# A change to a kernel

A Trainium2 kernel in raw Bass. Each change is traced through the code before it is run; then its result is given, and at the end why.

## The inputs

From the reference program:

~~~python
kernel_name = 'mk_adaln_d1_jaxref_r4_d2d41f'
~~~

The reference program's inputs, by name, type and shape:

~~~text
L0_attn_X: float32 [4, 512, 512]
L0_attn_W_in: float32 [512, 1536]
L0_attn_b_in: float32 [1536]
L0_attn_W_out: float32 [512, 512]
L0_attn_b_out: float32 [512]
L0_attn_gamma: float32 [512]
L0_attn_beta: float32 [512]
L0_ffn_W_up: float32 [512, 512]
L0_ffn_W_down: float32 [512, 512]
L0_ffn_W_gate: float32 [8, 512]
L0_ffn_W_expert: float32 [512, 512]
L0_c: float32 [4, 512]
L0_wmod: float32 [512, 3072]
~~~

## The kernel

This version passes the check below. Parts that the changes do not touch are left out, as marked.

~~~python
import concourse.bass as bass
from concourse import mybir
from contextlib import ExitStack
P = 128
B, S, D = 4, 512, 512
NT = S // P
NC = D // P
ROT = D // 4
NE = 8
NCOMP = 6
EPS = 1e-5
MIN_GATE = 0.25
IDENTITY_WEIGHT = 0.5
COL_GAMMA, COL_BETA, COL_BQ, COL_C, COL_WG = 0, NC, 2 * NC, 3 * NC, 3 * NC + NC * B
# ... lines 15 to 25 stand in the diff
SMALL_BANK = 7
def build(nc, X, cols, ident, rot, w, wmod, brow, out):
# ... lines 28 to 33 left out
    x_batch = X.rearrange("b (t p) d -> b p t d", p=P)
    out_batch = out.rearrange("b (t p) d -> b p t d", p=P)
    ROW_CA, ROW_SA, ROW_GA, ROW_GB = range(4)
    mod_rows = nc.dram_tensor("mod_rows", (4, B, D), f32, kind="Internal").ap()
    ctx = ExitStack()
    with ctx:
        def sb(name, shape, dt=f32):
            return ctx.enter_context(nc.sbuf_tensor(name, shape, dt))
        def sem(name):
            return ctx.enter_context(nc.semaphore(name))
        w_hi = sb("w_hi", [P, 4, NC, D], f32r)
        w_lo = sb("w_lo", [P, 4, NC, D], f32r)
        wg_r = sb("wg_r", [P, NC, 2 * NE], f32r)
        stage = sb("stage", [P, 2, NC * D])
        t_hi = sb("t_hi", [P, 2, NC, S], f32r)
        t_lo = sb("t_lo", [P, 2, NC, S], f32r)
        g_hi = sb("g_hi", [P, NC, S], f32r)
        g_lo = sb("g_lo", [P, NC, S], f32r)
        xs = sb("xs", [P, B * NT * D])
        hb = sb("hb", [P, 2, NT, D])
        z = sb("z", [P, NT, D])
        ca_bc = sb("ca_bc", [P, D])
        sa_bc = sb("sa_bc", [P, D])
        gate_bc = sb("gate_bc", [P, B * D])
        bkv_bc = sb("bkv_bc", [P, 2, D])
        bo_bc = sb("bo_bc", [P, D])
        rot_sb = sb("rot_sb", [P, NT, 2 * ROT])
        v_sb = sb("v_sb", [P, 2, D])
        es = v_sb
        prod = sb("prod", [P, D + 2 * ROT])
# ... lines 64 to 72 stand in the diff
        xnm = sb("xnm", [P, NT])
        fold = cross[:].rearrange("p (i r) -> p i r", i=2)
# ... lines 75 to 82 stand in the diff
        xmn = sb("xmn", [P, NT])
        xss = sb("xss", [P, NT])
        xst = sb("xst", [P, NT, 6])
        xmv = sb("xmv", [P, NT, 2])
        xve = sb("xve", [P, NT])
        xrs = sb("xrs", [P, NT])
# ... lines 89 to 97 left out
        xjunk = sb("xjunk", [P, D], mybir.dt.bfloat16)
        a_col = sb("a_col", [P, NC])
# ... lines 100 to 105 stand in the diff
        tex = sb("tex", [P, NT, 2])
        tsum = sb("tsum", [P, NT])
        trec = sb("trec", [P, NT])
        trw = sb("trw", [P, NT, 2])
        rsum = sb("rsum", [P, NT])
        ps = ctx.enter_context(nc.psum_tensor("ps", [P, 8, 512], f32))
# ... lines 112 to 117 stand in the diff
        wkv_in = [[sem(f"wkv_in{k}{i}") for i in range(2)] for k in range(NC)]
        w_in = [sem(f"w_in{i}") for i in range(7)]
        row_out = sem("row_out")
        ca_in = sem("ca_in")
        ga_in = sem("ga_in")
        gb_in = [sem(f"gb_in{b}") for b in range(B)]
        cst = sem("cst")
        c_exp = sem("c_exp")
        c_steps = sem("c_steps")
# ... lines 127 to 132 stand in the diff
        wlo_q = sem("wlo_q")
        wlo_k, wlo_v = sem("wlo_k"), sem("wlo_v")
# ... lines 135 to 141 stand in the diff
        bc_ps = sem("bc_ps")
        afold = sem("afold")
        xst_s, xmv_s, xve_s, xrs_s = (sem(n) for n in ("xst_s", "xmv_s", "xve_s", "xrs_s"))
        xnm_s = sem("xnm_s")
        xn_s = sem("xn_s")
        scaled0_s = sem("scaled0_s")
        scaled_s = sem("scaled_s")
        h1_s = sem("h1_s")
        hst_s, hmv_s, hve_s, hrs_s, hnm_s = (sem(n) for n in ("hst_s", "hmv_s", "hve_s", "hrs_s", "hnm_s"))
        z_s = sem("z_s")
        t_ps, t_full, t_his, t_los = (sem(n) for n in ("t_ps", "t_full", "t_his", "t_los"))
# ... lines 153 to 172 left out
        def wait(eng, s, v):
            if v > 0:
                eng.wait_ge(s, v)
        def tok(b, t):
            return slice((b * NT + t) * D, (b * NT + t + 1) * D)
        def x_slot(b):
            return xs[:, b * NT * D:(b + 1) * NT * D]
        def h_row_of(g, t):
            return hb[:, g % 2, t, :]
# ... lines 182 to 189 left out
            return None
        N_CONST = 3 * 16
# ... lines 192 to 229 stand in the diff
                sp.dma_start(ca_bc[:], mod_rows[ROW_CA, b:b + 1, :].to_broadcast([P, D])).then_inc(ca_in, 16)
                sp.dma_start(sa_bc[:], mod_rows[ROW_SA, b:b + 1, :].to_broadcast([P, D])).then_inc(ca_in, 16)
            def load_gate_b(b):
                sp.wait_ge(x2_dve, b * 2 + 2)
                sp.wait_ge(x2_pool, b * 2 + 2)
# ... lines 235 to 253 stand in the diff
            load_modulation(2)
            load_modulation(3)
# ... lines 256 to 258 left out
            sp.dma_start(w_raw[6], w[6]).then_inc(w_in[6], 16)
            load_gate_b(B - 1)
            for i in range((B - 1) * NT):
                sp.wait_ge(out_s, i + 1)
                sp.dma_start(out_rows[i], xs[:, i * D:(i + 1) * D]).then_inc(out_dma, 16)
            for i, (t, part, _) in enumerate(LAST_PARTS):
                sp.wait_ge(last_out, i + 1)
                sp.dma_start(out_rows[(B - 1) * NT + t][:, part], xs[:, tok(B - 1, t)][:, part]).then_inc(out_dma, 16)
            sp.wait_ge(out_dma, ((B - 1) * NT + len(LAST_PARTS)) * 16)
        @block.gpsimd
        def _(pool):
            def power(dst, src, n, s):
# ... lines 271 to 286 stand in the diff
                wait(pool, wgt_s, n - 1)
                power(rnm[:, t % 2, :], nsq[:, t % 2, :], 2, rnm_s)
                pool.wait_ge(rnm_s, n + 1)
                wait(pool, kacc, n - 1)
                nc.gpsimd.tensor_tensor(wgt[:, t % 2:t % 2 + 1], rnm[:, t % 2, 0:1], rnm[:, t % 2, 1:2],
                                        ALU.mult).then_inc(wgt_s, 1)
            def x2_out(b, t):
                pool.wait_ge(o_y, b * NT + t + 1)
                h = h_row_of(b, t)
                nc.gpsimd.tensor_tensor(h, h, gate_bc[:, b * D:(b + 1) * D], ALU.mult).then_inc(og_pool, 1)
                pool.wait_ge(og_pool, b * 2 + t - 1)
                nc.gpsimd.tensor_tensor(xs[:, tok(b, t)], xs[:, tok(b, t)], h, ALU.add).then_inc(x2_pool, 1)
            def base(g, t):
                pool.wait_ge(z_s, g * NT + t + 1)
# ... lines 301 to 307 stand in the diff
                    pool.wait_ge(ca_in, g * 32)
                nc.gpsimd.tensor_tensor(h_row_of(g, t), z[:, t, :], ca_bc[:], ALU.mult).then_inc(scaled_s, 1)
            def attention(b):
                if b == 0:
                    rstd_x(1)
                weight(b, 0)
                if b == 0:
                    pool.wait_ge(gate_out, 32)
                    scale_rows(1, 0)
                    scale_rows(1, 1)
                    scale_rows(1, 2)
                    weight(b, 1)
                    scale_rows(1, 3)
                    rstd_h(1, 0, 2)
                    weight(b, 2)
                    rstd_h(1, 2, 2)
# ... lines 324 to 343 left out
                if b == 0:
                    pool.wait_ge(const_in, N_CONST)
# ... lines 346 to 350 left out
                        base(b + 1, t)
                else:
# ... lines 353 to 361 stand in the diff
            rstd_h(B + 1, 0, NT)
            x2_out(B - 1, 2)
            x2_out(B - 1, 3)
            low_part(6, whi, (5,) * NC, wlo_down)
            for g in range(B + 2, 2 * B):
                rstd_h(g, 0, NT)
        @block.scalar
        def _(act):
            def split_hi(i):
                act.wait_ge(w_in[i], 16)
# ... lines 372 to 375 left out
                nc.scalar.activation(w_hi[:, W_ORDER[i]].rearrange("p k n -> p (k n)"), w_raw[i], ACT.Copy).then_inc(whi, 1)
            def norm_sums(b, t):
                n = b * NT + t
                wait(act, rnm_s, n - 1)
                k_rows, v_rows = ps[:, kv_pair(b, t)[0], :], v_sb[:, t % 2, :]
                for i, (src, ready) in enumerate(((k_rows, kb_s), (v_rows, kv_sb))):
                    act.wait_ge(ready, n + 1)
# ... lines 383 to 393 stand in the diff
                                         accum_out=xsum[:, t:t + 1]).then_inc(xsum_s, 1)
            def x_squares(g):
                act.wait_ge(xmn_s, g - 1)
                for t in range(NT):
                    act.wait_ge(xsum_s, (g - 2) * 2 * NT + NT + t)
                    nc.scalar.activation(xjunk[:], xs[:, tok(g, t)], ACT.Square, bias=xmn[:, t:t + 1],
# ... lines 400 to 406 stand in the diff
            def normalise(g, t0, n):
                act.wait_ge(hnm_s, g * NT + t0 + n)
                if t0 == 0:
                    wait(act, t_ps, g * NC)
                for t in range(t0, t0 + n):
                    src = h_row_of(g, t) if g < B else xs[:, tok(g - B, t)]
                    nc.scalar.activation(z[:, t, :], src, ACT.Identity, bias=hnm[:, t:t + 1],
                                         scale=hrs[:, t:t + 1]).then_inc(z_s, 1)
            def t_evac(g, c):
                n = g * NC + c
                act.wait_ge(t_ps, n + 1)
                whole = ps[:, T_BANKS[c % 2], :]
                if g >= B:
                    j = (g - B) * NC + c
                    scale, bias = cb_col[:, j:j + 1], sb_col[:, j:j + 1]
# ... lines 422 to 428 stand in the diff
                act.wait_ge(q_ps, n + 1)
                if c == 0:
                    act.wait_ge(ab_sb, b + 1)
                whole = ps[:, Q_BANKS[c], :]
                nc.scalar.activation(whole, whole, ACT.Identity,
                                     bias=ab_col[:, c:c + 1], scale=a_col[:, c:c + 1]).then_inc(q_full, 1)
                act.wait_ge(q_full, n + 1)
                nc.scalar.activation(g_hi[:, c, :], whole, ACT.Copy).then_inc(q_his, 1)
            def u_evac(b, c):
                act.wait_ge(u_ps, b * NC + c + 1)
                nc.scalar.activation(g_hi[:, c, :], ps[:, U_BANKS[c % 2], :], ACT.Relu).then_inc(u_his, 1)
            def e_evac(b, t):
# ... lines 441 to 445 left out
                else:
                    wait(act, d_y, (b * NT + t - 2) * 2 + 1)
                nc.scalar.activation(es[:, t % 2, :], ps[:, E_BANKS[t], :], ACT.Copy,
                                     scale=rsum[:, t:t + 1]).then_inc(es_s, 1)
            def attention(b):
# ... lines 451 to 454 left out
                if b == 0:
                    normalise_x(1)
                elif b + 2 < B:
                    x_sums(b + 2)
# ... lines 459 to 464 stand in the diff
                elif b < B - 1:
                    normalise(b + 1, 0, 2)
                norm_sums(b, 2)
                if b == 0:
                    normalise(1, 0, 2)
                    normalise(1, 2, 2)
                elif b < B - 1:
                    normalise(b + 1, 2, 2)
# ... lines 473 to 477 left out
                for c in range(NC):
                    t_evac(b + 1, c)
                if b + 2 < B:
                    normalise_x(b + 2)
            act.wait_ge(col_in, 16)
# ... lines 483 to 498 stand in the diff
                last = b == B - 1
                act.wait_ge(lg_ps, b + 1)
                nc.scalar.activation(lgt, ps[0:2 * NE, SMALL_BANK, :], ACT.Copy).then_inc(lg_t, 1)
# ... lines 502 to 523 left out
        def _(dve):
            v = nc.vector
            def split_lo(i):
                dve.wait_ge(whi, 4)
                r = W_ORDER[i]
                v.tensor_tensor(w_lo[:, r].rearrange("p k n -> p (k n)"), w_raw[i],
                                w_hi[:, r].rearrange("p k n -> p (k n)").bitcast(f32), ALU.subtract).then_inc(wlo, 1)
            def split_lo_out(k):
                dve.wait_ge(whi, 2)
# ... lines 533 to 539 stand in the diff
                for t in range(NT):
                    dve.wait_ge(xst_s, g * NT + t + 1)
                    v.bn_aggr(xmv[:, t, :], xst[:, t, :]).then_inc(xmv_s, 1)
                dve.wait_ge(xmv_s, g * NT + NT)
                v.tensor_scalar(xve[:], xmv[:, :, 1], EPS, None, ALU.add).then_inc(xve_s, 1)
            def x_mean(g):
                dve.wait_ge(xsum_s, (g - 2) * 2 * NT + NT)
                v.tensor_scalar(xmn[:], xsum[:], -1.0 / D, None, ALU.mult).then_inc(xmn_s, 1)
            def x_var(g):
                dve.wait_ge(xsum_s, (g - 1) * 2 * NT)
# ... lines 550 to 556 stand in the diff
                    dve.wait_ge(xmn_s, g - 1)
                    v.tensor_tensor(xnm[:], xmn[:], xrs[:], ALU.mult).then_inc(xnm_s, 1)
# ... lines 559 to 572 stand in the diff
            def x2_rows(g, t):
# ... lines 574 to 576 left out
                v.bn_stats(hst[:, t, :], xs[:, tok(g - B, t)]).then_inc(hst_s, 1)
            def h_aggr(g, t0, n):
                for t in range(t0, t0 + n):
                    dve.wait_ge(hst_s, g * NT + t + 1)
                    v.bn_aggr(hmv[:, t, :], hst[:, t, :]).then_inc(hmv_s, 1)
                dve.wait_ge(hmv_s, g * NT + t0 + n)
                v.tensor_scalar(hve[:, t0:t0 + n], hmv[:, t0:t0 + n, 1], EPS, None, ALU.add).then_inc(hve_s, n)
            def h_shift(g, t0, n):
# ... lines 585 to 590 stand in the diff
                                ALU.subtract).then_inc(t_los, 1)
            def kv_rows(b, t):
# ... lines 593 to 595 left out
                v.tensor_tensor(ps[:, k_bank, :], ps[:, k_bank, :], bkv_bc[:, 0, :], ALU.add).then_inc(kb_s, 1)
                wait(dve, nsq_s, (n - 1) * 2)
                v.tensor_tensor(v_sb[:, t % 2, :], ps[:, v_bank, :], bkv_bc[:, 1, :], ALU.add).then_inc(kv_sb, 1)
            def kv_products(b, t):
# ... lines 600 to 603 left out
                v.tensor_tensor(cross[:, 0:ROT], k[:, 0:ROT], val[:, ROT:2 * ROT], ALU.mult).then_inc(kcross, 1)
                v.tensor_tensor(cross[:, ROT:2 * ROT], k[:, ROT:2 * ROT], val[:, 0:ROT], ALU.mult).then_inc(kcross, 1)
                wait(dve, kacc, n)
                v.tensor_tensor(prod[:, 0:D], k, val, ALU.mult).then_inc(kprod, 1)
                dve.wait_ge(kcross, n * 2 + 2)
                v.tensor_tensor(prod[:, D + ROT:D + 2 * ROT], cross[:, 0:ROT], cross[:, ROT:2 * ROT],
                                ALU.add).then_inc(krot, 1)
                dve.wait_ge(kprod, n + 1)
                v.tensor_tensor(prod[:, D:D + ROT], prod[:, 0:ROT], prod[:, ROT:2 * ROT], ALU.subtract).then_inc(krot, 1)
# ... lines 613 to 643 left out
            def o_evac(b, t):
# ... lines 645 to 648 left out
                v.tensor_tensor(h, ps[:, O_BANKS[t], :], h, ALU.add).then_inc(o_y, 1)
            def x2_out(b, t):
                dve.wait_ge(o_y, b * NT + t + 1)
                h = h_row_of(b, t)
                v.tensor_tensor(h, h, gate_bc[:, b * D:(b + 1) * D], ALU.mult).then_inc(og_dve, 1)
                dve.wait_ge(og_dve, b * 2 + t + 1)
                v.tensor_tensor(xs[:, tok(b, t)], xs[:, tok(b, t)], h, ALU.add).then_inc(x2_dve, 1)
# ... lines 656 to 662 left out
            def attention(b):
# ... lines 664 to 666 left out
                        q_split(b - 1, c)
# ... lines 668 to 679 stand in the diff
                        x_mean(b + 2)
                kv_sum(b, 0)
                if 0 < b < B - 1:
                    h_row(b + 1, 0)
                    h_row(b + 1, 1)
# ... lines 685 to 692 left out
                if 0 < b < B - 1:
                    h_stats(b + 1, 0)
                    h_stats(b + 1, 1)
                    h_row(b + 1, 2)
                    h_row(b + 1, 3)
                    h_stats(b + 1, 2)
# ... lines 699 to 704 stand in the diff
                    h_stats(1, 1)
                    h_aggr(1, 0, 2)
                    x_mean(2)
                else:
                    h_shift(B, 0, NT)
# ... lines 710 to 713 left out
                if b == 0:
                    h_shift(1, 0, 2)
                    h_row(1, 2)
                    h_row(1, 3)
                    h_stats(1, 2)
                    h_stats(1, 3)
                    h_aggr(1, 2, 2)
                kv_products(b, 2)
                if b == 0:
                    h_shift(1, 2, 2)
                if b + 2 < B and b > 0:
                    x_shift(b + 2)
                kv_sum(b, 2)
                kv_rows(b, 3)
                kv_products(b, 3)
                t_split(b + 1, 0)
                t_split(b + 1, 1)
# ... lines 731 to 733 left out
                    x_var(2)
# ... lines 735 to 740 stand in the diff
            v.memset(half[:, 0:1], 1.0).then_inc(cst, 1)
# ... lines 742 to 807 stand in the diff
                    dve.wait_ge(ga_in, B * 16)
            def routing(b):
                dve.wait_ge(lg_ps2, b + 1)
                v.tensor_copy(lg2[:], ps[:, SMALL_BANK, 0:NT * 2 * NE].rearrange("p (t e) -> p t e", t=NT)).then_inc(lg_s, 1)
                dve.wait_ge(lg_s, b * 2 + 1)
                v.tensor_tensor(lg[:], lg2[:, :, 0:NE], lg2[:, :, NE:2 * NE], ALU.add).then_inc(lg_s, 1)
# ... lines 814 to 817 left out
                v.tensor_tensor(tdif[:], top8[:, :, 0:2], top8[:, :, 0:1].to_broadcast([P, NT, 2]),
                                ALU.subtract).then_inc(top_s, 1)
            def routing_sum(b):
                dve.wait_ge(ex_s, b + 1)
                v.tensor_tensor(tsum[:], tex[:, :, 0], tex[:, :, 1], ALU.add).then_inc(lg_sum, 1)
# ... lines 823 to 825 left out
                v.tensor_tensor(trw[:], tex[:], trec[:].rearrange("p (t o) -> p t o", o=1).to_broadcast([P, NT, 2]),
                                ALU.mult).then_inc(lg_sum, 1)
                dve.wait_ge(lg_sum, b * 3 + 3)
                v.tensor_tensor(rsum[:], trw[:, :, 0], trw[:, :, 1], ALU.add).then_inc(rsum_s, 1)
# ... lines 830 to 840 left out
            def d_evac_last(i):
                t, part, bank = LAST_PARTS[i]
# ... lines 843 to 857 left out
            def ffn(b):
                last = b == B - 1
# ... lines 860 to 896 left out
        def _(pe):
            mm = nc.tensor.matmul
            def three(dst, l_hi, l_lo, r_hi, r_lo, start, stop):
                mm(dst, l_hi, r_hi, start=start, stop=False)
                mm(dst, l_hi, r_lo, start=False, stop=False)
                return mm(dst, l_lo, r_hi, start=False, stop=stop)
            def mod_row(bank, src, sems):
                for k in range(NC):
                    pe.wait_ge(sems[k % len(sems)], 16)
# ... lines 906 to 918 stand in the diff
                wait(pe, t_los, g * NC + c - 1)
                for t in range(NT):
                    last = nc.tensor.transpose(ps[:, T_BANKS[c % 2], t * P:(t + 1) * P], z[:, t, c * P:(c + 1) * P], idn[:])
                last.then_inc(t_ps, 1)
            def kv_tile(b, t):
# ... lines 924 to 927 left out
                if b > 0 and t == 2:
# ... lines 929 to 935 stand in the diff
                        if t == 0:
                            pe.wait_ge(split, k + 1)
                        last = three(ps[:, bank, :], hi, lo, w_hi[:, r, k, :], w_lo[:, r, k, :], k == 0, k == NC - 1)
                last.then_inc(kv_ps, 1)
            def feature_chunk(g, bank, r, c, s):
                for k in range(NC):
                    last = three(ps[:, bank, :], w_hi[:, r, k, c * P:(c + 1) * P], w_lo[:, r, k, c * P:(c + 1) * P],
                                 t_hi[:, g % 2, k, :], t_lo[:, g % 2, k, :], k == 0, k == NC - 1)
                last.then_inc(s, 1)
            def a_sums(b):
                pe.wait_ge(afold, b * 3 + 3)
                pe.wait_ge(t_los, (b + 1) * NC + 3)
# ... lines 948 to 951 left out
                mm(a[:, 3:4], acc[:, 3 * P:4 * P], half[:, 0:1], start=True, stop=True).then_inc(a_ps, 1)
            def out_rows_of(b):
                for t in range(NT):
                    for k in range(NC):
# ... lines 956 to 958 left out
                        done = three(ps[:, O_BANKS[t], :], g_hi[:, k, t * P:(t + 1) * P], g_lo[:, k, t * P:(t + 1) * P],
                                     w_hi[:, WO, k, :], w_lo[:, WO, k, :], k == 0, k == NC - 1)
                    done.then_inc(o_ps, 1)
            def attention(b):
# ... lines 963 to 973 stand in the diff
                        pe.wait_ge(kv_sb, b * NT + 3)
                        pe.wait_ge(kprod, b * NT + 3)
                    feature_chunk(b, Q_BANKS[c], WQ, c, q_ps)
# ... lines 977 to 981 left out
                        transposes(b + 1, 3)
# ... lines 983 to 1002 stand in the diff
                for k in range(NC):
                    if b == 0 and t == 0:
                        pe.wait_ge(wlo_expert, k + 1)
                    done = three(ps[:, E_BANKS[t], :], t_hi[:, b % 2, k, t * P:(t + 1) * P], t_lo[:, b % 2, k, t * P:(t + 1) * P],
                                 w_hi[:, WEXP, k, :], w_lo[:, WEXP, k, :], k == 0, k == NC - 1)
                done.then_inc(e_ps, 1)
            def ffn(b):
                last = b == B - 1
                pe.wait_ge(t_los, (b + B) * NC + NC)
# ... lines 1012 to 1060 left out
def layout(inputs):
# ... lines 1062 to 1067 left out
    w_in = a["L0_attn_W_in"].reshape(D, 3, D)[:, :, perm]
# ... lines 1069 to 1071 left out
    wmod = a["L0_wmod"].reshape(D, NCOMP, D)
# ... lines 1073 to 1099 left out
~~~

## The check

Each version is built for the chip and then run in the instruction-level simulator with its race detector on. The run must end, and the outputs must be finite and agree with the reference within bounds. A version can fail by a data race, a semaphore race, a deadlock, NaN or inf, wrong values, a read of memory that it has not written, or a refusal by the build. The simulator fills memory that was never written with NaN and refuses most reads of bytes that still belong to an earlier tile.

## Change 1, to the kernel above

~~~diff
--- before.py
+++ after.py
@@ -15,11 +15,12 @@
 COLS = COL_WG + NC * NE
 WK, WV, WQ, WO = range(4)
 WUP, WEXP, WDOWN = WK, WV, WQ
-X_PAIR, Y_PAIR = (0, 1), (2, 3)
-Q_BANKS = (4, 5, 2, 3)
-O_BANKS = (4, 5, 2, 3)
+X_PAIR, Y_PAIR = (2, 3), (0, 1)
+Q_BANKS = (4, 5, 0, 1)
+O_BANKS = (4, 5, 0, 1)
 U_BANKS = (4, 5)
-E_BANKS = (0, 1, 2, 3)
+E_BANKS = (2, 3, 0, 1)
+MOD_BANK, MODT_BANK = 4, 5
 D_BANKS = (4, 5)
 T_BANKS = (6, 7)
 SUM_BANK = 6
@@ -64,9 +65,7 @@
         cross = sb("cross", [P, 2 * ROT])
         acc = sb("acc", [P, D + 2 * ROT])
         rows = v_sb[0:B]
-        sign = gate_bc[0:B, 0:2 * D].rearrange("p (a d) -> p a d", a=2)
-        gate_rows = hb[0:B, 1, 0:2]
-        gate_abs = hb[0:B, 1, 2:4]
+        mod_raw, mod_abs, mod_sign, gate_rows = (xs[:, ((B - 1) * NT + i) * D:((B - 1) * NT + i + 1) * D] for i in range(4))
         col = sb("col", [P, COLS])
         idn = sb("idn", [P, P])
         half = sb("half", [P, 2])
@@ -75,8 +74,7 @@
         pair = sb("pair", [P, 2, ROT])
         ones = pair[0:1, 0, :]
         expo = sb("expo", [P, NT])
-        sc = sb("sc", [P, NC * B])
-        sc_t = sb("sc_t", [P, 3, NC * B])
+        sc = sb("sc", [P, NC * B + 32 - B])
         cb_col = sb("cb_col", [P, B * NC])
         sb_col = sb("sb_col", [P, B * NC])
         xsum = sb("xsum", [P, NT])
@@ -100,6 +98,7 @@
         ab_col = sb("ab_col", [P, NC])
         lgt = prod[0:2 * NE, 0:S]
         lg2 = sb("lg2", [P, NT, 2 * NE])
+        sc_t = lg2[:, 0:3, :]
         lg = sb("lg", [P, NT, NE])
         top8 = sb("top8", [P, NT, 8])
         tdif = sb("tdif", [P, NT, 2])
@@ -112,6 +111,7 @@
         col_in = sem("col_in")
         const_in = sem("const_in")
         x_in = sem("x_in")
+        x0_in = sem("x0_in")
         wm_in = [sem(f"wm_in{i}") for i in range(NCOMP)]
         ca_w = [sem(f"ca_w{k}") for k in range(NC)]
         sa_w = [sem(f"sa_w{k}") for k in range(NC)]
@@ -127,6 +127,10 @@
         wg_hi_s = sem("wg_hi_s")
         mod_ps = sem("mod_ps")
         mod_sb = sem("mod_sb")
+        mod_row_s = sem("mod_row_s")
+        sign_s, gate_s = sem("sign_s"), sem("gate_s")
+        modt_ps, col_sb = sem("modt_ps"), sem("col_sb")
+        t0_full = sem("t0_full")
         whi_k, whi_v = sem("whi_k"), sem("whi_v")
         whi = sem("whi")
         wlo = sem("wlo")
@@ -135,7 +139,7 @@
         wlo_out = sem("wlo_out")
         wlo_expert, wlo_down = sem("wlo_expert"), sem("wlo_down")
         ident_in = sem("ident_in")
-        g2_s = sem("g2_s")
+        abs_s = sem("abs_s")
         gate_out = sem("gate_out")
         lg_t = sem("lg_t")
         lg_ps2 = sem("lg_ps2")
@@ -192,38 +196,30 @@
         HALF = D // 2
         LAST_PARTS = [(0, slice(0, D), 4), (1, slice(0, D), 5), (2, slice(0, D), 6), (3, slice(0, HALF), 7), (3, slice(HALF, D), 4)]
         W_ORDER = (WK, WV, WQ, WO, WUP, WEXP, WDOWN)
+        MODS = ((2, x_slot(3)), (5, gate_bc[:]), (4, stage[:, 0, :]), (3, stage[:, 1, :]))
         w_raw = (stage[:, 0, :], stage[:, 1, :], x_slot(2), stage[:, 0, :], stage[:, 1, :], stage[:, 0, :], stage[:, 1, :])
         @block.sync
         def _(sp):
             sp.dma_start(col[:], cols).then_inc(col_in, 16)
             for k in range(NC):
                 sp.dma_start(x_slot(2)[:, k * D:(k + 1) * D], wmod[1][:, k * D:(k + 1) * D]).then_inc(ca_w[k], 16)
-            sp.dma_start(x_slot(0).rearrange("p (t d) -> p t d", t=NT), x_batch[0]).then_inc(x_in, 16)
+            for i in range(2):
+                sp.dma_start(x_slot(0)[:, 2 * i * D:2 * (i + 1) * D].rearrange("p (t d) -> p t d", t=2),
+                             x_batch[0][:, 2 * i:2 * i + 2, :]).then_inc(x0_in, 16)
             for k in range(NC):
                 sp.dma_start(x_slot(3)[:, k * D:(k + 1) * D], wmod[0][:, k * D:(k + 1) * D]).then_inc(sa_w[k], 16)
-            sp.dma_start(x_slot(1), wmod[2]).then_inc(wm_in[2], 16)
-            sp.dma_start(gate_bc[:], wmod[4]).then_inc(wm_in[4], 16)
             sp.dma_start(idn[:], ident).then_inc(ident_in, 16)
-            sp.wait_ge(mod_ps, 1)
-            sp.dma_start(x_slot(2), wmod[5]).then_inc(wm_in[5], 16)
-            sp.wait_ge(mod_ps, 2)
-            sp.dma_start(x_slot(3), wmod[3]).then_inc(wm_in[3], 16)
             for k in range(NC):
                 for i in range(2):
                     sp.dma_start(w_raw[i][:, k * D:(k + 1) * D], w[i][:, k * D:(k + 1) * D]).then_inc(wkv_in[k][i], 16)
-            sp.wait_ge(mod_ps, 5)
-            sp.dma_start(w_raw[2], w[2]).then_inc(w_in[2], 16)
             sp.wait_ge(mod_sb, 2)
             sp.dma_start(mod_rows[ROW_CA], rows[:, 0, :]).then_inc(row_out, 16)
             sp.dma_start(mod_rows[ROW_SA], rows[:, 1, :]).then_inc(row_out, 16)
-            sp.wait_ge(mod_sb, 5)
-            sp.dma_start(mod_rows[ROW_GA], gate_rows[:, 0, :]).then_inc(gate_out, 16)
-            sp.dma_start(mod_rows[ROW_GB], gate_rows[:, 1, :]).then_inc(gate_out, 16)
             sp.dma_start(bkv_bc[:].rearrange("p a d -> p (a d)"), brow[0:1, 0:2 * D].to_broadcast([P, 2 * D])).then_inc(const_in, 16)
             sp.dma_start(rot_sb[:], rot).then_inc(const_in, 16)
-            sp.dma_start(bo_bc[:], brow[0:1, 2 * D:3 * D].to_broadcast([P, D])).then_inc(const_in, 16)
             def load_x(b):
-                sp.wait_ge(x_in, b * 16)
+                if b > 1:
+                    sp.wait_ge(x_in, (b - 1) * 16)
                 sp.dma_start(x_slot(b).rearrange("p (t d) -> p t d", t=NT), x_batch[b]).then_inc(x_in, 16)
             def load_modulation(b):
                 sp.wait_ge(h1_s, b * NT)
@@ -235,19 +231,30 @@
                 sp.dma_start(gate_bc[:, b * D:(b + 1) * D],
                              mod_rows[ROW_GB, b:b + 1, :].to_broadcast([P, D])).then_inc(gb_in[b], 16)
             load_x(1)
+            sp.wait_ge(mod_ps, 2)
+            sp.dma_start(MODS[0][1], wmod[MODS[0][0]]).then_inc(wm_in[MODS[0][0]], 16)
             sp.wait_ge(row_out, 32)
             load_modulation(1)
+            sp.dma_start(MODS[1][1], wmod[MODS[1][0]]).then_inc(wm_in[MODS[1][0]], 16)
+            sp.dma_start(w_raw[2], w[2]).then_inc(w_in[2], 16)
+            sp.wait_ge(wlo_k, NC)
+            sp.dma_start(MODS[2][1], wmod[MODS[2][0]]).then_inc(wm_in[MODS[2][0]], 16)
+            sp.wait_ge(wlo_v, NC)
+            sp.dma_start(MODS[3][1], wmod[MODS[3][0]]).then_inc(wm_in[MODS[3][0]], 16)
+            sp.dma_start(bo_bc[:], brow[0:1, 2 * D:3 * D].to_broadcast([P, D])).then_inc(const_in, 16)
+            sp.wait_ge(mod_ps, 3)
+            sp.dma_start(w_raw[3], w[3]).then_inc(w_in[3], 16)
+            sp.wait_ge(gate_s, 1)
+            sp.dma_start(mod_rows[ROW_GA], gate_rows[0:B, :]).then_inc(gate_out, 16)
+            sp.dma_start(mod_rows[ROW_GB], gate_rows[32:32 + B, :]).then_inc(gate_out, 16)
             sp.wait_ge(gate_out, 32)
             for b in range(B):
                 sp.dma_start(gate_bc[:, b * D:(b + 1) * D],
                              mod_rows[ROW_GA, b:b + 1, :].to_broadcast([P, D])).then_inc(ga_in, 16)
-            sp.wait_ge(wlo_k, NC)
-            sp.dma_start(w_raw[3], w[3]).then_inc(w_in[3], 16)
             sp.wait_ge(wlo_q, NC)
             load_x(2)
-            sp.wait_ge(mod_ps, 6)
+            sp.wait_ge(modt_ps, 1)
             load_x(3)
-            sp.wait_ge(wlo_v, NC)
             sp.dma_start(w_raw[4], w[4]).then_inc(w_in[4], 16)
             sp.wait_ge(wlo_out, NC)
             sp.dma_start(w_raw[5], w[5]).then_inc(w_in[5], 16)
@@ -271,16 +278,23 @@
                 nc.gpsimd.tensor_tensor(dst, src, expo[:, 0:n], ALU.pow).then_inc(s, 1)
             def rstd_x(g):
                 pool.wait_ge(xve_s, g + 1)
+                if g == 1:
+                    pool.wait_ge(h1_s, NT)
                 power(xrs[:], xve[:], NT, xrs_s)
             def rstd_h(g, t0, n):
                 pool.wait_ge(hve_s, g * NT + t0 + n)
                 wait(pool, z_s, g * NT)
                 nc.gpsimd.tensor_tensor(hrs[:, t0:t0 + n], hve[:, t0:t0 + n], expo[:, 0:n], ALU.pow).then_inc(hrs_s, n)
+            def low_chunk(i, k, s):
+                nc.gpsimd.tensor_tensor(w_lo[:, W_ORDER[i], k, :], w_raw[i][:, k * D:(k + 1) * D],
+                                        w_hi[:, W_ORDER[i], k, :].bitcast(f32), ALU.subtract).then_inc(s, 1)
             def low_part(i, hi_ready, counts, s):
                 for k in range(NC):
                     pool.wait_ge(hi_ready, counts[k])
-                    nc.gpsimd.tensor_tensor(w_lo[:, W_ORDER[i], k, :], w_raw[i][:, k * D:(k + 1) * D],
-                                            w_hi[:, W_ORDER[i], k, :].bitcast(f32), ALU.subtract).then_inc(s, 1)
+                    low_chunk(i, k, s)
+            def low_kv(i, k):
+                pool.wait_ge(whi_v if i else whi_k, k + 1)
+                low_chunk(i, k, wlo_v if i else wlo_k)
             def weight(b, t):
                 n = b * NT + t
                 pool.wait_ge(nsq_s, n * 2 + 2)
@@ -301,7 +315,7 @@
                 h = h_row_of(g, t)
                 nc.gpsimd.tensor_tensor(h, h, bo_bc[:], ALU.add).then_inc(base_s, 1)
             def scale_rows(g, t):
-                pool.wait_ge(xn_s, g * NT + t + 1)
+                pool.wait_ge(xn_s, (g - 1) * NT + t + 1)
                 if g >= 2:
                     pool.wait_ge(x2_dve if t < 2 else x2_pool, (g - 2) * 2 + t % 2 + 1)
                 if t == 0:
@@ -353,9 +367,16 @@
                     low_part(5, whi, (3,) * NC, wlo_expert)
             pool.wait_ge(cst, 4)
             rstd_x(0)
-            rstd_h(0, 0, 2)
-            rstd_h(0, 2, 2)
-            low_part(0, whi_k, (1, 2, 3, 4), wlo_k)
+            low_kv(0, 0)
+            low_kv(1, 0)
+            rstd_h(0, 0, 1)
+            low_kv(0, 1)
+            rstd_h(0, 1, 1)
+            low_kv(1, 1)
+            rstd_h(0, 2, 1)
+            low_kv(0, 2)
+            rstd_h(0, 3, 1)
+            low_kv(1, 2)
             low_part(2, whi, (1,) * NC, wlo_q)
             for b in range(B):
                 attention(b)
@@ -383,11 +404,22 @@
                     wait(act, nsq_s, n * 2 + i)
                     nc.scalar.activation(sqj[:], src, ACT.Square,
                                          accum_out=nsq[:, t % 2, i:i + 1]).then_inc(nsq_s, 1)
-            def split_hi_k(k):
-                act.wait_ge(wkv_in[k][0], 16)
-                nc.scalar.activation(w_hi[:, WK, k, :], w_raw[0][:, k * D:(k + 1) * D], ACT.Copy).then_inc(whi_k, 1)
+            def split_hi_kv(i, k):
+                act.wait_ge(wkv_in[k][i], 16)
+                nc.scalar.activation(w_hi[:, W_ORDER[i], k, :], w_raw[i][:, k * D:(k + 1) * D],
+                                     ACT.Copy).then_inc(whi_v if i else whi_k, 1)
+            def t0_evac(t):
+                act.wait_ge(t_ps, t + 1)
+                bank = ps[:, T_BANKS[t % 2], :]
+                for c in range(NC):
+                    part = bank[:, c * P:(c + 1) * P]
+                    nc.scalar.activation(part, part, ACT.Identity, bias=col[:, COL_BETA + c:COL_BETA + c + 1],
+                                         scale=col[:, COL_GAMMA + c:COL_GAMMA + c + 1]).then_inc(t0_full, 1)
+                act.wait_ge(t0_full, (t + 1) * NC)
+                nc.scalar.activation(t_hi[:, 0, :, t * P:(t + 1) * P], bank.rearrange("p (c s) -> p c s", c=NC),
+                                     ACT.Copy).then_inc(t_his, 1)
             def x_sums(g):
-                act.wait_ge(x_in, g * 16 + 16)
+                act.wait_ge(x_in, g * 16)
                 for t in range(NT):
                     wait(act, xsum_s, (g - 2) * 2 * NT + t)
                     nc.scalar.activation(xjunk[:], xs[:, tok(g, t)], ACT.Identity,
@@ -400,7 +432,7 @@
                                          accum_out=xss[:, t:t + 1]).then_inc(xsum_s, 1)
             def normalise_x(g):
                 wait(act, t_ps, g * NC)
-                act.wait_ge(xnm_s, g + 1)
+                act.wait_ge(xnm_s, g)
                 for t in range(NT):
                     nc.scalar.activation(z[:, t, :], xs[:, tok(g, t)], ACT.Identity, bias=xnm[:, t:t + 1],
                                          scale=xrs[:, t:t + 1]).then_inc(xn_s, 1)
@@ -422,7 +454,7 @@
                 else:
                     scale, bias = col[:, COL_GAMMA + c:COL_GAMMA + c + 1], col[:, COL_BETA + c:COL_BETA + c + 1]
                 nc.scalar.activation(whole, whole, ACT.Identity, bias=bias, scale=scale).then_inc(t_full, 1)
-                act.wait_ge(t_full, n + 1)
+                act.wait_ge(t_full, n + 1 - NC)
                 nc.scalar.activation(t_hi[:, g % 2, c, :], whole, ACT.Copy).then_inc(t_his, 1)
             def q_evac(b, c):
                 n = b * NC + c
@@ -459,6 +491,10 @@
                     x_squares(b + 2)
                 norm_sums(b, 1)
                 if b == 0:
+                    act.wait_ge(mod_ps, 3)
+                    nc.scalar.activation(mod_abs, ps[:, MOD_BANK, :], ACT.Abs, scale=2.0).then_inc(abs_s, 1)
+                    act.wait_ge(abs_s, 1)
+                    nc.scalar.activation(mod_raw, ps[:, MOD_BANK, :], ACT.Copy).then_inc(mod_row_s, 1)
                     split_hi(3)
                     x_sums(2)
                     x_squares(2)
@@ -483,16 +519,22 @@
             nc.scalar.activation(sc_t[:, 0, :], col[:, COL_C:COL_C + NC * B], ACT.Exp, scale=-1.0).then_inc(c_exp, 1)
             nc.scalar.activation(wg_r[:, :, 0:NE], col[:, COL_WG:COLS].rearrange("p (k e) -> p k e", k=NC),
                                  ACT.Copy).then_inc(wg_hi_s, 1)
-            normalise_x(0)
-            normalise(0, 0, 2)
-            normalise(0, 2, 2)
-            act.wait_ge(mod_ps, 5)
-            nc.scalar.activation(gate_abs, ps[0:B, 4:6, :], ACT.Abs, scale=2.0).then_inc(g2_s, 1)
-            for c in range(NC):
-                split_hi_k(c)
-                t_evac(0, c)
+            act.wait_ge(mod_ps, 2)
+            nc.scalar.activation(rows[:, 1, :], ps[0:B, 1, :], ACT.Copy).then_inc(mod_sb, 1)
+            for k in range(3):
+                split_hi_kv(0, k)
+                split_hi_kv(1, k)
+            normalise(0, 0, 1)
+            t0_evac(0)
+            normalise(0, 1, 1)
+            split_hi_kv(0, 3)
+            split_hi_kv(1, 3)
+            normalise(0, 2, 1)
+            t0_evac(1)
+            normalise(0, 3, 1)
             split_hi(2)
-            act.wait_ge(mod_sb, 6)
+            t0_evac(2)
+            t0_evac(3)
             for b in range(B):
                 attention(b)
             def ffn(b):
@@ -533,7 +575,7 @@
                 v.tensor_tensor(w_lo[:, WO, k, :], w_raw[3][:, k * D:(k + 1) * D],
                                 w_hi[:, WO, k, :].bitcast(f32), ALU.subtract).then_inc(wlo_out, 1)
             def x_stats(g):
-                dve.wait_ge(x_in, g * 16 + 16)
+                dve.wait_ge(x_in, g * 16)
                 for t in range(NT):
                     v.bn_stats(xst[:, t, :], xs[:, tok(g, t)]).then_inc(xst_s, 1)
             def x_aggr(g):
@@ -550,7 +592,7 @@
                 v.tensor_scalar(xve[:], xss[:], 1.0 / D, EPS, ALU.mult, ALU.add).then_inc(xve_s, 1)
             def x_shift(g):
                 dve.wait_ge(xrs_s, g + 1)
-                wait(dve, xn_s, g * NT)
+                wait(dve, xn_s, (g - 1) * NT)
                 if g < 2:
                     v.scalar_tensor_tensor(xnm[:], xmv[:, :, 0], -1.0, xrs[:], ALU.mult, ALU.mult).then_inc(xnm_s, 1)
                 else:
@@ -559,14 +601,10 @@
             def h_row(g, t):
                 n = g * NT + t
                 h = h_row_of(g, t)
-                if g == 0:
-                    dve.wait_ge(scaled0_s, t + 1)
-                    v.tensor_tensor(h, h, ps[:, 3, :], ALU.add).then_inc(h1_s, 1)
-                else:
-                    dve.wait_ge(scaled_s, n + 1 - NT)
-                    if t == 0:
-                        dve.wait_ge(ca_in, g * 32)
-                    v.tensor_tensor(h, h, sa_bc[:], ALU.add).then_inc(h1_s, 1)
+                dve.wait_ge(scaled_s, n + 1 - NT)
+                if t == 0:
+                    dve.wait_ge(ca_in, g * 32)
+                v.tensor_tensor(h, h, sa_bc[:], ALU.add).then_inc(h1_s, 1)
             def h_stats(g, t):
                 dve.wait_ge(h1_s, g * NT + t + 1)
                 v.bn_stats(hst[:, t, :], h_row_of(g, t)).then_inc(hst_s, 1)
@@ -585,6 +623,11 @@
                 dve.wait_ge(hrs_s, g * NT + t0 + n)
                 v.scalar_tensor_tensor(hnm[:, t0:t0 + n], hmv[:, t0:t0 + n, 0], -1.0, hrs[:, t0:t0 + n],
                                        ALU.mult, ALU.mult).then_inc(hnm_s, n)
+            def t0_split(t):
+                dve.wait_ge(t_his, t + 1)
+                at = slice(t * P, (t + 1) * P)
+                v.tensor_tensor(t_lo[:, 0, :, at], ps[:, T_BANKS[t % 2], :].rearrange("p (c s) -> p c s", c=NC),
+                                t_hi[:, 0, :, at].bitcast(f32), ALU.subtract).then_inc(t_los, 1)
             def t_split(g, c):
                 dve.wait_ge(t_his, g * NC + c + 1)
                 v.tensor_tensor(t_lo[:, g % 2, c, :], ps[:, T_BANKS[c % 2], :], t_hi[:, g % 2, c, :].bitcast(f32),
@@ -668,12 +711,15 @@
                 if b == 0:
                     x_stats(1)
                     x_aggr(1)
-                    dve.wait_ge(const_in, N_CONST)
+                    dve.wait_ge(const_in, 32)
                     dve.wait_ge(row_out, 32)
                 kv_rows(b, 0)
                 if b == 0:
                     x_shift(1)
+                    t0_split(2)
                 kv_products(b, 0)
+                if b == 0:
+                    t0_split(3)
                 if b > 0:
                     finish_rows(b - 1)
                     if b + 2 < B:
@@ -699,6 +745,7 @@
                     h_stats(b + 1, 3)
                     h_aggr(b + 1, 0, NT)
                 elif b == 0:
+                    mod_gates()
                     h_row(1, 0)
                     h_row(1, 1)
                     h_stats(1, 0)
@@ -735,6 +782,7 @@
                 t_split(b + 1, 2)
                 t_split(b + 1, 3)
                 if b == 0:
+                    mod_cols()
                     x_shift(2)
                     for k in range(NC):
                         split_lo_out(k)
@@ -742,66 +790,67 @@
             v.memset(half[:, 1:2], 0.5).then_inc(cst, 1)
             v.memset(ones, 1.0).then_inc(cst, 1)
             v.memset(expo[:], -0.5).then_inc(cst, 1)
+            v.memset(sc[:, NC * B:], 0.0).then_inc(cst, 1)
             dve.wait_ge(c_exp, 1)
             v.tensor_scalar(sc_t[:, 1, :], sc_t[:, 0, :], 1.0, None, ALU.add).then_inc(c_steps, 1)
             dve.wait_ge(c_steps, 1)
             v.reciprocal(sc_t[:, 2, :], sc_t[:, 1, :]).then_inc(c_steps, 1)
             dve.wait_ge(c_steps, 2)
-            v.tensor_tensor(sc[:], sc_t[:, 2, :], col[:, COL_C:COL_C + NC * B], ALU.mult).then_inc(c_steps, 1)
+            v.tensor_tensor(sc[:, 0:NC * B], sc_t[:, 2, :], col[:, COL_C:COL_C + NC * B], ALU.mult).then_inc(c_steps, 1)
             dve.wait_ge(wg_hi_s, 1)
             v.tensor_tensor(wg_r[:, :, NE:2 * NE], col[:, COL_WG:COLS].rearrange("p (k e) -> p k e", k=NC),
                             wg_r[:, :, 0:NE].bitcast(f32), ALU.subtract).then_inc(c_steps, 1)
-            x_stats(0)
-            x_aggr(0)
             dve.wait_ge(mod_ps, 1)
             v.tensor_scalar(rows[:, 0, :], ps[0:B, 0, :], 1.0, None, ALU.add).then_inc(mod_sb, 1)
-            x_shift(0)
-            dve.wait_ge(mod_ps, 2)
-            v.tensor_copy(rows[:, 1, :], ps[0:B, 1, :]).then_inc(mod_sb, 1)
-            def scale_row0(t):
-                dve.wait_ge(bc_ps, 1)
-                dve.wait_ge(xn_s, t + 1)
-                v.tensor_tensor(h_row_of(0, t), z[:, t, :], ps[:, 2, :], ALU.mult).then_inc(scaled0_s, 1)
-            scale_row0(0)
-            scale_row0(1)
-            dve.wait_ge(bc_ps, 2)
-            h_row(0, 0)
-            h_row(0, 1)
-            h_stats(0, 0)
-            h_stats(0, 1)
-            h_aggr(0, 0, 2)
-            scale_row0(2)
-            scale_row0(3)
-            h_shift(0, 0, 2)
-            h_row(0, 2)
-            h_row(0, 3)
-            h_stats(0, 2)
-            h_stats(0, 3)
-            h_aggr(0, 2, 2)
-            dve.wait_ge(mod_ps, 4)
-            v.tensor_scalar(cb_col[:].rearrange("p (b c) -> p c b", c=NC),
-                            ps[:, 0, 0:NC * B].rearrange("p (c b) -> p c b", c=NC), 1.0, None, ALU.add).then_inc(mod_sb, 1)
-            h_shift(0, 2, 2)
-            def split_v(k):
-                raw, hi = w_raw[1][:, k * D:(k + 1) * D], w_hi[:, WV, k, :]
-                dve.wait_ge(wkv_in[k][1], 16)
-                v.tensor_copy(hi, raw).then_inc(whi_v, 1)
-                dve.wait_ge(whi_v, k + 1)
-                v.tensor_tensor(w_lo[:, WV, k, :], raw, hi.bitcast(f32), ALU.subtract).then_inc(wlo_v, 1)
-            split_v(0)
-            dve.wait_ge(g2_s, 1)
-            v.tensor_scalar(sign, ps[0:B, 4:6, :], 0.0, 0.5, ALU.is_ge, ALU.subtract).then_inc(mod_sb, 1)
-            dve.wait_ge(mod_sb, 4)
-            v.scalar_tensor_tensor(gate_rows, gate_abs, 2 * MIN_GATE, sign, ALU.max, ALU.mult).then_inc(mod_sb, 1)
-            t_split(0, 0)
-            split_v(1)
-            dve.wait_ge(mod_ps, 6)
-            v.tensor_copy(sb_col[:].rearrange("p (b c) -> p c b", c=NC),
-                          ps[:, 1, 0:NC * B].rearrange("p (c b) -> p c b", c=NC)).then_inc(mod_sb, 1)
-            t_split(0, 1)
-            for c in range(2, NC):
-                split_v(c)
-                t_split(0, c)
+            for t in range(NT):
+                if t % 2 == 0:
+                    dve.wait_ge(x0_in, 16 + t * 8)
+                v.bn_stats(xst[:, t, :], xs[:, tok(0, t)]).then_inc(xst_s, 1)
+            x_aggr(0)
+            dve.wait_ge(bc_ps, 1)
+            for t in range(NT):
+                v.scalar_tensor_tensor(h_row_of(0, t), xs[:, tok(0, t)], xmv[:, t, 0:1], ps[:, 2, :],
+                                       ALU.subtract, ALU.mult).then_inc(scaled0_s, 1)
+            def h_row0(t):
+                if t == 0:
+                    dve.wait_ge(xrs_s, 1)
+                    dve.wait_ge(bc_ps, 2)
+                dve.wait_ge(scaled0_s, t + 1)
+                h = h_row_of(0, t)
+                v.scalar_tensor_tensor(h, h, xrs[:, t:t + 1], ps[:, 3, :], ALU.mult, ALU.add).then_inc(h1_s, 1)
+                h_stats(0, t)
+            def split_lo_kv(i, k):
+                dve.wait_ge(whi_v if i else whi_k, k + 1)
+                dve.wait_ge(wlo_v if i else wlo_k, k)
+                v.tensor_tensor(w_lo[:, W_ORDER[i], k, :], w_raw[i][:, k * D:(k + 1) * D],
+                                w_hi[:, W_ORDER[i], k, :].bitcast(f32), ALU.subtract).then_inc(wlo_v if i else wlo_k, 1)
+            def mod_gates():
+                dve.wait_ge(mod_row_s, 1)
+                v.tensor_scalar(mod_sign, ps[:, MOD_BANK, :], 0.0, 0.5, ALU.is_ge, ALU.subtract).then_inc(sign_s, 1)
+                dve.wait_ge(sign_s, 1)
+                v.scalar_tensor_tensor(gate_rows, mod_abs, 2 * MIN_GATE, mod_sign, ALU.max, ALU.mult).then_inc(gate_s, 1)
+            def mod_cols():
+                dve.wait_ge(modt_ps, 1)
+                turned = ps[:, MODT_BANK, :].rearrange("p (c j b) -> p j b c", c=NC, j=4)
+                v.tensor_scalar(cb_col[:].rearrange("p (b c) -> p b c", c=NC), turned[:, 2, 0:B, :], 1.0, None,
+                                ALU.add).then_inc(col_sb, 1)
+                v.tensor_copy(sb_col[:].rearrange("p (b c) -> p b c", c=NC), turned[:, 3, 0:B, :]).then_inc(col_sb, 1)
+            h_row0(0)
+            h_aggr(0, 0, 1)
+            h_row0(1)
+            h_aggr(0, 1, 1)
+            h_shift(0, 0, 1)
+            h_row0(2)
+            h_aggr(0, 2, 1)
+            h_shift(0, 1, 1)
+            h_row0(3)
+            h_aggr(0, 3, 1)
+            h_shift(0, 2, 1)
+            t0_split(0)
+            h_shift(0, 3, 1)
+            split_lo_kv(0, 3)
+            split_lo_kv(1, 3)
+            t0_split(1)
             for b in range(B):
                 attention(b)
                 if b == 0:
@@ -906,13 +955,26 @@
                     last = mm(ps[0:B, bank, :], sc[:, k * B:(k + 1) * B], src[:, k * D:(k + 1) * D],
                               start=(k == 0), stop=(k == NC - 1))
                 last.then_inc(mod_ps, 1)
-            def mod_col(bank, src, s):
-                pe.wait_ge(s, 16)
+            def mod_rest():
+                for _, s in zip(range(4), MODS):
+                    pe.wait_ge(wm_in[s[0]], 16)
+                for k in range(NC):
+                    for j in range(4):
+                        last = mm(ps[32 * j:32 * j + 32, MOD_BANK, :], sc[:, k * B:k * B + 32],
+                                  MODS[j][1][:, k * D:(k + 1) * D], start=(k == 0), stop=(k == NC - 1),
+                                  tile_position=(0, 32 * j))
+                last.then_inc(mod_ps, 1)
+            def mod_turn():
+                pe.wait_ge(mod_row_s, 1)
                 for c in range(NC):
-                    for k in range(NC):
-                        last = mm(ps[:, bank, c * B:(c + 1) * B], src[:, k * D + c * P:k * D + (c + 1) * P],
-                                  sc[:, k * B:(k + 1) * B], start=(k == 0), stop=(k == NC - 1))
-                last.then_inc(mod_ps, 1)
+                    last = nc.tensor.transpose(ps[:, MODT_BANK, c * P:(c + 1) * P], mod_raw[:, c * P:(c + 1) * P], idn[:])
+                last.then_inc(modt_ps, 1)
+            def transposes0(t):
+                pe.wait_ge(z_s, t + 1)
+                wait(pe, t_los, t - 1)
+                for c in range(NC):
+                    last = nc.tensor.transpose(ps[:, T_BANKS[t % 2], c * P:(c + 1) * P], z[:, t, c * P:(c + 1) * P], idn[:])
+                last.then_inc(t_ps, 1)
             def transposes(g, c):
                 if c == 0:
                     pe.wait_ge(z_s, g * NT + NT)
@@ -929,7 +991,9 @@
                     pe.wait_ge(o_y, (b - 1) * NT + NT)
                 banks = kv_pair(b, t)
                 for k in range(NC):
-                    if t == 0:
+                    if b == 0 and k == 0:
+                        pe.wait_ge(t_los, t + 1)
+                    if b > 0 and t == 0:
                         pe.wait_ge(t_los, b * NC + k + 1)
                     lo, hi = t_lo[:, b % 2, k, t * P:(t + 1) * P], t_hi[:, b % 2, k, t * P:(t + 1) * P]
                     for bank, r, split in zip(banks, (WK, WV), (wlo_k, wlo_v)):
@@ -963,11 +1027,23 @@
                 kv_tile(b, 0)
                 if b > 0:
                     out_rows_of(b - 1)
+                else:
+                    transposes0(2)
+                    transposes0(3)
                 for t in range(1, NT):
+                    if b == 0 and t == 1:
+                        pe.wait_ge(h1_s, NT)
                     kv_tile(b, t)
+                    if b == 0 and t == 1:
+                        mod_rest()
+                    if b == 0 and t == 2:
+                        mod_turn()
                 for c in range(NC):
                     if b == 0 and c == 0:
                         pe.wait_ge(wlo_q, NC)
+                        pe.wait_ge(sign_s, 1)
+                    if b == 0 and c == 1:
+                        pe.wait_ge(col_sb, 2)
                     if c < 2:
                         wait(pe, o_y, (b - 1) * NT + c + 1)
                     else:
@@ -983,20 +1059,16 @@
                 a_sums(b)
             pe.wait_ge(c_steps, 3)
             mod_row(0, x_slot(2), ca_w)
-            mod_row(1, x_slot(3), sa_w)
-            for i in range(2):
+            def broadcast0(i):
                 pe.wait_ge(mod_sb, i + 1)
                 mm(ps[:, 2 + i, :], ones, rows[0:1, i, :], start=True, stop=True).then_inc(bc_ps, 1)
-            mod_row(4, x_slot(1), wm_in[2:3])
-            mod_col(0, gate_bc[:], wm_in[4])
-            mod_row(5, x_slot(2), wm_in[5:6])
+            broadcast0(0)
+            mod_row(1, x_slot(3), sa_w)
+            broadcast0(1)
             pe.wait_ge(ident_in, 16)
-            transposes(0, 0)
-            transposes(0, 1)
-            mod_col(1, x_slot(3), wm_in[3])
-            transposes(0, 2)
-            transposes(0, 3)
-            pe.wait_ge(mod_sb, 6)
+            transposes0(0)
+            transposes0(1)
+            pe.wait_ge(mod_sb, 2)
             for b in range(B):
                 attention(b)
             def expert_rows(b, t):
~~~

### Trace

1. The hunks, in order:
- PSUM bank constants are permuted; `MOD_BANK`=4, `MODT_BANK`=5.
- `mod_raw`, `mod_abs`, `mod_sign`, `gate_rows` are the four 512-column tiles of `x_slot(3)`.
- `sc` grows to 16+28=44 columns; `sc_t` aliases `lg2[:, 0:3, :]`.
- New semaphores: `x0_in`, `mod_row_s`, `sign_s`, `gate_s`, `modt_ps`, `col_sb`, `t0_full`, `abs_s`.
- SP: x batch 0 arrives as two DMAs on `x0_in`; `x_in` counts drop by 16; `MODS` loads, `w_raw[2]`, `w_raw[3]`, `bo_bc` and the gate rows move.
- Pool: `rstd_x(1)` waits `h1_s`; `low_kv`; `xn_s` offset; new prologue.
- ACT: `split_hi_kv`, `t0_evac`, offsets on `x_in`, `xnm_s`, `t_full`; reads of bank 4; new prologue.
- DVE: offsets, `t0_split`, `const_in` wait of 32, `mod_gates`, `mod_cols`, `split_lo_kv`, new prologue.
- PE: `mod_rest`, `mod_turn`, `transposes0`, waits on `t_los`, `h1_s`, `sign_s`, `col_sb`.

2. `x0_in`. SP runs `for i in range(2): sp.dma_start(x_slot(0)[...], ...).then_inc(x0_in, 16)`. Trip 0 fills tokens 0 and 1, trip 1 fills tokens 2 and 3. No wait stands between them, so both are in flight on one semaphore.
DVE runs `dve.wait_ge(x0_in, 16 + t * 8)` for even t: 16 at t=0, 32 at t=2.
Does 16 mean that the first DMA has landed? The Trainium skill, "DMA: Bandwidth & Descriptors", states that each of up to 16 engines posts its own increment, that completion is not FIFO per issuing engine, and that with two DMAs on one semaphore the later one's increments can fill the count. So 16 can be made from the first DMA, the second, or a mix.
`bn_stats` on `tok(0, 0)` and `tok(0, 1)` has no other wait on that data. The wait of 32 is the full total and is sound. The wait of 16 is a semaphore race, present in the program on every schedule, in the DVE prologue.

3. `x_in`. `load_x(1)` gives 16; `load_x(2)` first waits 16 and gives 32; `load_x(3)` waits 32 and gives 48. Readers wait `g * 16`: 16, 32, 48. Each value has one meaning, in contrast to step 2.

4. `const_in`. `bkv_bc` and `rot_sb` give 32. `bo_bc` follows `sp.wait_ge(wlo_v, NC)`, with no wait on `const_in` before it. DVE raises `wlo_v` to 4 in `split_lo_kv(1, 3)`, and only later reaches `dve.wait_ge(const_in, 32)`. The `bo_bc` increments are therefore not ordered after that wait.

5. `mod_sb` now has two writers. DVE adds 1 after `mod_ps` 1; ACT adds 1 after `mod_ps` 2. PE waits for 1 in `broadcast0(0)` before it issues `mod_row(1, ...)`, which alone produces `mod_ps` 2. The value 1 can only be the DVE increment at that point. Closed.

6. `wlo_k` and `wlo_v` have two writers. Pool gives 1, 2, 3 for k=0..2. DVE waits `whi_k` or `whi_v` 4 and `wlo_k` or `wlo_v` 3, then gives 4. PE waits k+1, and SP waits 4. The DVE wait on 3 fixes the order of the increments.

7. `sc` and `sc_t`. `mod_rest` reads `sc[:, k*4:k*4+32]`; k=3 spans 12..43, inside 44 columns. Columns 16..43 come from the new memset. It is the fifth `cst` increment, so Pool's wait for 4 still covers `expo`. PE's `c_steps` 3 comes from later DVE instructions on a FIFO queue. `sc_t` is [P,3,16], written by ACT and DVE before it is read; `routing` rewrites `lg2` far later.

8. Staging reuse.
- `x_slot(3)`: `wmod[2]` loads after `mod_ps` 2. `mod_abs` is written after `mod_ps` 3. `load_x(3)` follows `gate_out` 32 and `modt_ps` 1.
- `stage[:,0]` and `stage[:,1]`: reloaded after `wlo_k` 4 and `wlo_v` 4; `w[3]` and `w[4]` load after `mod_ps` 3.
- `gate_bc`: broadcast after `gate_s` 1, which lies downstream of `mod_ps` 3.
- `x_slot(2)`: `w[2]` follows `mod_ps` 2.
Each overwrite has its wait.

9. Bank 4. `mod_rest` opens four groups, each with `start` at k=0, in partitions 0, 32, 64, 96. The Trainium skill, "PSUM — Partial Sum Buffer", says groups in different quadrants of one bank are independent. The tile column `32 * j` equals the output's start partition. All 128 partitions are written. Readers go ACT Abs, ACT Copy, then DVE behind `mod_row_s`, then the Q write behind `sign_s`. No two engines overlap there.

10. Banks 6 and 7. `transposes0(2)` waits `t_los` 1 before rewriting bank 6, and `transposes0(3)` waits 2 for bank 7. `t0_split(t)` waits `t_his` t+1. For g=1, c=0, `t_full` is waited at n+1−NC = 1, which matches since batch 0 counts on `t0_full`. `xnm_s` and `xn_s` both start at g=1, and their offsets agree.

11. Banks 0 to 3. `kv_pair` is left out, so the bank pair of `kv_tile(0, 0)` cannot be fixed. The printed guards are `mod_sb` 2 for banks 0 and 1, and `h1_s` 4 before tile 1 for banks 2 and 3.

12. Prologue liveness. `h1_s` 4 needs Pool's `rstd_h(0,1,1)`, which needs `whi_k` 2 and ACT's `mod_ps` 2; all are reachable. `split_hi(2)` needs `w_in[2]`, issued after `h1_s` 4. `t0_evac(2)` needs `kv_tile(0,0)`, which needs `wlo_k` and `wlo_v` 4 and `t_los` 1 from DVE's prologue. No cycle appears up to here.

13. `col_sb`. PE waits `col_sb` 2 at c=1 of the Q loop. DVE issues `mod_cols()` after `t_split(1, 3)`, which needs `t_his` 8, hence `t_evac(1, 3)`, hence `transposes(1, 3)` on PE. That call is printed inside the Q loop, after `feature_chunk`, under a condition. If it runs at c ≥ 1, PE and DVE wait on each other for ever. The condition is in lines left out, so the cycle is possible and not shown. It would come late in `attention(0)`.

14. Weighing. The `x0_in` wait of 16 is certain from the printed lines and sits before nearly all other new work. The `col_sb` cycle rests on unseen lines and comes after it. No printed operand breaks an engine or memory rule. The forecast is a stop at the `x0_in` wait with a semaphore race, with a deadlock at `col_sb` as the next candidate.

Verdict before the run: it fails with a semaphore race (chance of passing: 4 in 100).

### Result

The version failed with a semaphore race.

~~~text
SemaphoreRace: DVE (I-1023) waits for semaphore $103 x0_in >= 16, which can be met by SP (I-57) (incremented it to 16) and also by SP (I-58) (incremented it to 32): on hardware the wait may pass after either.
~~~

## Trying a fix

Step 2 found it: the message's DVE wait `x0_in >= 16` can be met by either half load, SP I-57 or I-58. Each half needs its own semaphore. For step 4's `const_in` wait of 32, SP also collects 32 before it loads `bo_bc`.

~~~diff
--- before.py
+++ after.py
@@ -112,5 +112,5 @@
         const_in = sem("const_in")
         x_in = sem("x_in")
-        x0_in = sem("x0_in")
+        x0_in = [sem(f"x0_in{i}") for i in range(2)]
         wm_in = [sem(f"wm_in{i}") for i in range(NCOMP)]
         ca_w = [sem(f"ca_w{k}") for k in range(NC)]
@@ -206,5 +206,5 @@
             for i in range(2):
                 sp.dma_start(x_slot(0)[:, 2 * i * D:2 * (i + 1) * D].rearrange("p (t d) -> p t d", t=2),
-                             x_batch[0][:, 2 * i:2 * i + 2, :]).then_inc(x0_in, 16)
+                             x_batch[0][:, 2 * i:2 * i + 2, :]).then_inc(x0_in[i], 16)
             for k in range(NC):
                 sp.dma_start(x_slot(3)[:, k * D:(k + 1) * D], wmod[0][:, k * D:(k + 1) * D]).then_inc(sa_w[k], 16)
@@ -242,4 +242,5 @@
             sp.wait_ge(wlo_v, NC)
             sp.dma_start(MODS[3][1], wmod[MODS[3][0]]).then_inc(wm_in[MODS[3][0]], 16)
+            sp.wait_ge(const_in, 32)
             sp.dma_start(bo_bc[:], brow[0:1, 2 * D:3 * D].to_broadcast([P, D])).then_inc(const_in, 16)
             sp.wait_ge(mod_ps, 3)
@@ -805,5 +806,5 @@
             for t in range(NT):
                 if t % 2 == 0:
-                    dve.wait_ge(x0_in, 16 + t * 8)
+                    dve.wait_ge(x0_in[t // 2], 16)
                 v.bn_stats(xst[:, t, :], xs[:, tok(0, t)]).then_inc(xst_s, 1)
             x_aggr(0)
~~~

Each half of `x_slot(0)` now has one DMA on one semaphore, and the `bo_bc` increment is ordered after the two that DVE counts. One more semaphore is used, and the added SP wait depends only on loads issued earlier, so it closes no cycle. The main risk is what the race hid: the `col_sb` wait at `c == 1`, whose cycle rests on left-out lines, and the unseen bank pairs of `kv_pair`. Passing is somewhat more likely than not. Chance of passing: 62 in 100.

The patched version deadlocked.

~~~text
DeadlockException: Deadlock detected!
simulate(): machine quiescent with 40 timeline(s) still parked — deadlock:
  core 0 I-110: parked on SemWait { wait: SyncWait { sync_type: semaphore, id: 160, ant_name: Some("wlo_out"), wait_mode: sem_ge_imm, wait_value: Some(4), wait_reg: None }, receive_overhead_ns: 0 }
  core 0 I-1231: parked on SemWait { wait: SyncWait { sync_type: semaphore, id: 187, ant_name: Some("t_his"), wait_mode: sem_ge_imm, wait_value: Some(5), wait_reg: None }, receive_overhead_ns: 7 }
  core 0 I-1233: parked on DeviceAcquire { device: Engine { engine: DVE, component: WAIT_STAGE }, role: OTHER, parts: DeviceParts { mask: 65535, mode: 0 } }
  core 0 I-1236: parked on DeviceAcquire { device: Engine { engine: DVE, component: WAIT_STAGE }, role: OTHER, parts: DeviceParts { mask: 65535, mode: 0 } }
[cut]
~~~

### A second try, on top of the first

The run shows the first fault gone and another, which it hid. DVE's I-1231 is parked on `t_his >= 5`, the wait of `t_split(1, 0)`; SP's I-110 waits for `wlo_out >= 4`, which DVE raises later. The message is cut before any PE entry. Count 5 needs `t_evac(1, 0)`, hence `transposes(1, 0)`. PE likely issues that after its `col_sb` wait of 2 at `c == 1`, as step 13 suspected for `transposes(1, 3)`. The change put `mod_cols()`, the only writer of `col_sb`, behind all four `t_split(1, c)`. The repair has to read bank 5 before them. `modt_ps` 1 comes from `mod_turn()`, before the Q loop. Moving the call keeps PE's guard on bank 5.

~~~diff
--- before.py
+++ after.py
@@ -775,4 +775,6 @@
                 kv_rows(b, 3)
                 kv_products(b, 3)
+                if b == 0:
+                    mod_cols()
                 t_split(b + 1, 0)
                 t_split(b + 1, 1)
@@ -784,5 +786,4 @@
                 t_split(b + 1, 3)
                 if b == 0:
-                    mod_cols()
                     x_shift(2)
                     for k in range(NC):
~~~

`mod_cols()` now needs only `modt_ps` 1, which PE raises after `kv_tile(0, 2)`, so `col_sb` reaches 2 without any transpose of batch 1 and PE can pass `c == 1`. No count, semaphore or space changes, and `cb_col` and `sb_col` are merely written earlier. The risk is that the cut entries hold another wait, or that a later fault in left-out lines appears. Passing is likely, since the printed bank guards agree. Chance of passing: 77 in 100.

The patched version passed the check.

The passing run bears out that separate semaphores and the earlier `mod_cols()` clear both stops, without a run on a chip. Each stop is removed at its cause. That PE stood at `col_sb` was guessed from left-out lines, though the pass supports it.

## Why change 1 failed

The rule comes from the first message and from the Trainium skill, "DMA: Bandwidth & Descriptors": where only a wait on its count shows that one DMA has landed, another DMA's increments on the same semaphore must be ordered after that wait or after the increments that it counts; if they are not, the wait must take the full total, or the two DMAs get separate semaphores. The original kernel loaded batch 0 as one DMA on `x_in`, and `load_x` waited on `x_in` before issuing the next. A chip would be exposed too: the skill page reports stale partitions on trn2 from this pattern (not run for this kernel).

The deadlock has another rule: on in-order queues, the instruction that satisfies a wait must not stand behind work that needs something the waiting engine issues later. Before the change, PE waited for `mod_sb` 6 ahead of `attention(0)`, and DVE supplied that count in its prologue, so no split of batch 1 could hold it up.

The trace in hindsight. Step 2 decided the first stop, by the right cause. Step 13 named the kind of cycle that stopped the first patched version, as the next candidate after the race. It traced the cycle through `transposes(1, 3)`, while the run stopped already at the first split of batch 1. The condition on these calls is left out, so their place in the Q loop remains likely and not shown. The patched version, which moved only `mod_cols()` between the deadlock and the pass, supports that reading.

Step 4 took up `dve.wait_ge(const_in, 32)`, 32 of 48. In the version that failed, no printed line orders the `bo_bc` increment after that wait or after the two increments that it counts. The first try supplied that order.

Step 11 rested on the left-out `kv_pair`. The patched version ran to its end with the permuted banks, so the check found no fault in them.

To carry over. When one load is split into several DMAs so that a consumer can start on the first part, check that each wait can be met only by the increments that it is meant to count. A wait for the full total of all the parts is sound. A partial count on a semaphore shared by DMAs in flight together does not say which part has landed. When a new wait is added to an engine, also check that its producer does not stand in a queue behind work that needs this engine's later instructions.
